# A change to a kernel

A Trainium2 kernel in Tile for eight cores. Each change is traced through the code before it is run; then its result is given, and at the end why.

## The inputs

From the reference program:

~~~python
kernel_name = 'mk_xattn_ffn_d1_seqx_r4_0d354f'
~~~

The reference program's inputs, by name, type and shape, before any split over the cores:

~~~text
x: bfloat16 [4, 512, 256]
ctx_1024: bfloat16 [4, 512, 256]
mask_Bx1x1xS2_ff0: bfloat16 [4, 1, 1, 512]
L0_xattn_W_Q: bfloat16 [16, 256, 64]
L0_xattn_W_K: bfloat16 [16, 256, 64]
L0_xattn_W_V: bfloat16 [16, 256, 64]
L0_xattn_W_O: bfloat16 [16, 64, 256]
L0_xattn_b_Q: bfloat16 [16, 64]
L0_xattn_b_K: bfloat16 [16, 64]
L0_xattn_b_V: bfloat16 [16, 64]
L0_xattn_b_O: bfloat16 [256]
L0_ffn_shared_w1: bfloat16 [512, 256]
L0_ffn_shared_w2: bfloat16 [256, 512]
L0_ffn_expert_w1: bfloat16 [8, 512, 256]
L0_ffn_expert_w2: bfloat16 [8, 256, 512]
L0_ffn_router_w: bfloat16 [8, 256]
L0_ffn_ln_gamma: bfloat16 [256]
L0_ffn_ln_beta: bfloat16 [256]
~~~

## The kernel

This version passes the check below. Lines that stand in the diff are not repeated here, as marked.

~~~python
# ... lines 1 to 7 stand in the diff
ALU = mybir.AluOpType
AX = mybir.AxisListType
ALL = ("core_a", "core_b", "hbm")
GROUPS = [list(range(8))]
# ... lines 12 to 18 stand in the diff
        "L0_ffn_shared_w1": (ALL, None),
        "L0_ffn_shared_w2": (ALL, None),
# ... lines 21 to 26 stand in the diff
    wq, wk, wv, wo = (ins["L0_xattn_W_" + c] for c in "QKVO")
    bq, bk, bv, bo = (ins["L0_xattn_b_" + c] for c in "QKVO")
    sw1, sw2 = ins["L0_ffn_shared_w1"], ins["L0_ffn_shared_w2"]
    ew1, ew2 = ins["L0_ffn_expert_w1"], ins["L0_ffn_expert_w2"]
    rw, gam, bet = ins["L0_ffn_router_w"], ins["L0_ffn_ln_gamma"], ins["L0_ffn_ln_beta"]
# ... lines 32 to 342 stand in the diff
~~~

## The check

Each version is built for the chip and then run in the instruction-level simulator with its race detector on. The run must end, and the outputs must be finite and agree with the reference within bounds. A version can fail by a data race, a semaphore race, a deadlock, NaN or inf, wrong values, a read of memory that it has not written, or a refusal by the build. The simulator fills memory that was never written with NaN and refuses most reads of bytes that still belong to an earlier tile. Tile gives a tile its slot at its first write; tiles of one tag take their slots in the order in which the code first writes them, while other ready work may be reordered; a deadlock over slots is found when the kernel is built.

## Change 1, to the kernel above

~~~diff
--- before.py
+++ after.py
@@ -1,7 +1,6 @@
 import concourse.bass as bass
 from concourse import mybir
 from concourse.masks import make_identity
-from concourse.kernels.custom_comms.mesh import tile_mesh_allgather_device
 F32 = mybir.dt.float32
 BF16 = mybir.dt.bfloat16
 ACT = mybir.ActivationFunctionType
@@ -12,7 +11,7 @@
 EPS = 1e-5
 SHIFT = 20.0
 def input_shard_spec():
-    return {
+    spec = {
         "x": (("core_a", "core_b"), None, None),
         "ctx_1024": (("core_a", "core_b"), None, None),
         "mask_Bx1x1xS2_ff0": (("core_a", "core_b"), None, None, None),
@@ -21,6 +20,11 @@
         "L0_ffn_expert_w1": (ALL, None, None),
         "L0_ffn_expert_w2": (ALL, None, None),
     }
+    for c in "QKVO":
+        spec["L0_xattn_W_" + c] = ("hbm", None, None)
+    for c in "QKV":
+        spec["L0_xattn_b_" + c] = ("hbm", None)
+    return spec
 def kernel(tc, ins, outs):
     nc = tc.nc
     x, ctx, amask = ins["x"], ins["ctx_1024"], ins["mask_Bx1x1xS2_ff0"]
@@ -32,311 +36,367 @@
     out = outs[0]
     V, S, T, G = nc.vector, nc.scalar, nc.tensor, nc.gpsimd
     par_sp = nc.sync.partition_id() % 2
-    par_g = nc.vector.partition_id() % 2
-    with (
-        tc.sbuf_pool(name="const", bufs=1) as cp,
-        tc.sbuf_pool(name="work", bufs=2) as wp,
-        tc.psum_pool(name="psw", bufs=2) as psw,
-        tc.psum_pool(name="pss", bufs=4) as pss,
-    ):
-        ctx_t = cp.tile([128, 4, 256], BF16, name="ctx_t")
-        nc.sync.dma_start(ctx_t[:], ctx[0].rearrange("(k p) m -> p k m", p=128))
-        wk_t = cp.tile([128, 2, 1024], BF16, name="wk_t")
-        for j in range(2):
-            nc.scalar.dma_start(wk_t[:, j, :].rearrange("p (h d) -> p h d", d=64), wk.rearrange("h (j p) d -> j p h d", j=2)[j])
-        x_t = cp.tile([128, 2, 256], BF16, name="x_t")
-        nc.sync.dma_start(
-            x_t[:].unsqueeze(2),
-            x[0].rearrange("(t p two) m -> p t two m", t=2, two=2)[:, :, bass.ds(par_sp, 1), :],
-        )
-        rows = cp.tile([48, 128], BF16, name="rows")
-        nc.sync.dma_start(rows[0:8, :], bq.rearrange("(c a) d -> c (a d)", a=2))
-        nc.sync.dma_start(rows[8:16, :], bk.rearrange("(c a) d -> c (a d)", a=2))
-        nc.sync.dma_start(rows[16:24, :], bv.rearrange("(c a) d -> c (a d)", a=2))
-        nc.sync.dma_start(rows[24:26, :], gam.rearrange("(c p) -> c p", p=128))
-        nc.sync.dma_start(rows[26:28, :], bet.rearrange("(c p) -> c p", p=128))
-        nc.sync.dma_start(rows[28:44, :], rw.rearrange("e (c p) -> (e c) p", p=128))
-        nc.sync.dma_start(rows[44:48, :], amask[0, 0].rearrange("a (c p) -> (a c) p", p=128))
-        wq_t = cp.tile([128, 2, 1024], BF16, name="wq_t")
-        for j in range(2):
-            nc.scalar.dma_start(wq_t[:, j, :].rearrange("p (h d) -> p h d", d=64), wq.rearrange("h (j p) d -> j p h d", j=2)[j])
-        wv_t = cp.tile([128, 2, 1024], BF16, name="wv_t")
-        for j in range(2):
-            nc.sync.dma_start(wv_t[:, j, :].rearrange("p (h d) -> p h d", d=64), wv.rearrange("h (j p) d -> j p h d", j=2)[j])
-        w1n = cp.tile([128, 4, 256], BF16, name="w1n")
-        nc.sync.dma_start(w1n[:], ew1[0].rearrange("(k p) m -> p k m", p=128))
-        w2n = cp.tile([128, 2, 512], BF16, name="w2n")
-        nc.sync.dma_start(w2n[:], ew2[0].rearrange("(k p) m -> p k m", p=128))
-        s1n = cp.tile([64, 256], BF16, name="s1n")
-        nc.sync.dma_start(s1n[:], sw1[:, :])
-        s2n = cp.tile([32, 512], BF16, name="s2n")
-        nc.sync.dma_start(s2n[:], sw2[:, :])
-        wo_t = cp.tile([128, 8, 256], BF16, name="wo_t")
-        nc.scalar.dma_start(wo_t[:], wo.rearrange("h d m -> (h d) m").rearrange("(c p) m -> p c m", p=128))
-        bo_t = cp.tile([128, 256], BF16, name="bo_t")
-        nc.sync.dma_start(bo_t[:], bo[:].unsqueeze(0).to_broadcast([128, 256]))
-        ident = cp.tile([128, 128], BF16, name="ident")
-        make_identity(nc, ident[:])
-        m2 = cp.tile([128, 64, 2], BF16, name="m2")
-        G.memset(m2[:], 1.0)
-        G.affine_select(
-            out=m2[:], in_=m2[:], compare_op=ALU.is_ge, fill=0.0, base=0,
-            pattern=[[2, 64], [1, 2]], channel_multiplier=-1,
-        )
-        msk = cp.tile([128, 64], BF16, name="msk")
-        V.tensor_copy(msk[:].unsqueeze(2), m2[:, :, bass.ds(par_g, 1)])
-        desc = cp.tile([128, 8], F32, name="desc")
-        G.iota(desc[:], pattern=[[-1, 8]], base=8, channel_multiplier=0, allow_small_or_imprecise_dtypes=True)
-        mhalf = cp.tile([128, 2], F32, name="mhalf")
-        G.memset(mhalf[:], -0.5)
-        nshift = cp.tile([128, 1], F32, name="nshift")
-        G.memset(nshift[:], -SHIFT)
-        S.preload_act_table(ACT.Exp)
-        rps = pss.tile([128, 48], BF16, tag="s", name="rps")
-        T.transpose(rps[:], rows[:], ident[0:48, 0:48])
-        vec = cp.tile([128, 48], F32, name="vec")
-        V.tensor_copy(vec[:], rps[:])
-        rwT = cp.tile([128, 16], BF16, name="rwT")
-        V.tensor_copy(rwT[:], rps[:, 28:44])
-        em = cp.tile([128, 4], F32, name="em")
-        S.activation(em[:], vec[:, 44:48], ACT.Exp)
-        cT = cp.tile([128, 2, 512], BF16, name="cT")
-        for j in range(2):
-            ps = pss.tile([128, 512], BF16, tag="s", name="ps_c")
+    pid_v = nc.vector.partition_id()
+    par_v = pid_v % 2
+    peer_v = nc.s_assert_within(pid_v + 1 - 2 * par_v, 0, 7)
+    cp_cm = tc.sbuf_pool(name="const", bufs=1)
+    wp_cm = tc.sbuf_pool(name="work", bufs=2)
+    psw_cm = tc.psum_pool(name="psw", bufs=2)
+    pss_cm = tc.psum_pool(name="pss", bufs=4)
+    with cp_cm as cp, wp_cm as wp, psw_cm as psw, pss_cm as pss:
+        wall = cp.tile([128, 8, 2048], BF16, name="wall")
+        wsh1 = cp.tile([128, 2, 512], BF16, name="wsh1")
+        wsh2 = cp.tile([128, 4, 256], BF16, name="wsh2")
+        recv = cp.tile([128, 8, 512], BF16, name="recv")
+        every = [cp.tile([128, 8, 256], BF16, name=f"every{t}") for t in range(2)]
+        with tc.collective(
+            replica_groups=GROUPS,
+            shared_outs=[wall[:], wsh1[:], wsh2[:], recv[:], every[0][:], every[1][:]],
+            sems=4,
+        ) as cc:
+            s_w, s_x, s_y0, s_y1 = cc.sems
+            ctx_t = cp.tile([128, 4, 256], BF16, name="ctx_t")
+            nc.sync.dma_start(ctx_t[:], ctx[0].rearrange("(k p) m -> p k m", p=128))
+            wk_t = cp.tile([128, 2, 512], BF16, name="wk_t")
+            wq_t = cp.tile([128, 2, 512], BF16, name="wq_t")
+            wv_t = cp.tile([128, 2, 512], BF16, name="wv_t")
+            def load_w(dst, src):
+                for j in range(2):
+                    nc.scalar.dma_start(
+                        dst[:, j, :].rearrange("p (h d) -> p h d", d=64),
+                        src.rearrange("h (j p) d -> j p h d", j=2)[j],
+                    )
+            load_w(wk_t, wk)
+            rows = cp.tile([34, 128], BF16, name="rows")
+            nc.sync.dma_start(rows[0:4, :], bk.rearrange("(c a) d -> c (a d)", a=2))
+            nc.sync.dma_start(rows[4:8, :], bq.rearrange("(c a) d -> c (a d)", a=2))
+            x_t = cp.tile([128, 2, 2, 256], BF16, name="x_t")
+            xv = x[0].rearrange("(t p two) m -> p t two m", t=2, two=2)
+            nc.sync.dma_start(x_t[:, 0].unsqueeze(2), xv[:, :, bass.ds(1 - par_sp, 1), :])
+            nc.sync.dma_start(x_t[:, 1].unsqueeze(2), xv[:, :, bass.ds(par_sp, 1), :])
+            nc.sync.dma_start(rows[8:12, :], amask[0, 0].rearrange("a (c p) -> (a c) p", p=128))
+            nc.sync.dma_start(rows[12:16, :], bv.rearrange("(c a) d -> c (a d)", a=2))
+            load_w(wq_t, wq)
+            load_w(wv_t, wv)
+            w1n = cp.tile([128, 4, 256], BF16, name="w1n")
+            nc.sync.dma_start(w1n[:], ew1[0].rearrange("(k p) m -> p k m", p=128))
+            w2n = cp.tile([128, 2, 512], BF16, name="w2n")
+            nc.sync.dma_start(w2n[:], ew2[0].rearrange("(k p) m -> p k m", p=128))
+            s1n = cp.tile([64, 256], BF16, name="s1n")
+            nc.sync.dma_start(s1n[:], sw1[:, :])
+            s2n = cp.tile([32, 512], BF16, name="s2n")
+            nc.sync.dma_start(s2n[:], sw2[:, :])
+            wo_t = cp.tile([128, 4, 256], BF16, name="wo_t")
+            nc.sync.dma_start(wo_t[:], wo.rearrange("h d m -> (h d) m").rearrange("(c p) m -> p c m", p=128))
+            bo_t = cp.tile([128, 256], BF16, name="bo_t")
+            nc.sync.dma_start(bo_t[:], bo[:].unsqueeze(0).to_broadcast([128, 256]))
+            rows2 = cp.tile([20, 128], BF16, name="rows2")
+            nc.sync.dma_start(rows2[0:2, :], gam.rearrange("(c p) -> c p", p=128))
+            nc.sync.dma_start(rows2[2:4, :], bet.rearrange("(c p) -> c p", p=128))
+            nc.sync.dma_start(rows2[4:20, :], rw.rearrange("e (c p) -> (e c) p", p=128))
+            ident = cp.tile([128, 128], BF16, name="ident")
+            make_identity(nc, ident[:])
+            mhalf = cp.tile([128, 4], F32, name="mhalf")
+            G.memset(mhalf[:], -0.5)
+            nshift = cp.tile([128, 1], F32, name="nshift")
+            G.memset(nshift[:], -SHIFT)
+            m2 = cp.tile([128, 64, 2], BF16, name="m2")
+            G.memset(m2[:], 1.0)
+            G.affine_select(
+                out=m2[:], in_=m2[:], compare_op=ALU.is_ge, fill=0.0, base=0,
+                pattern=[[2, 64], [1, 2]], channel_multiplier=-1,
+            )
+            desc = cp.tile([128, 8], F32, name="desc")
+            G.iota(desc[:], pattern=[[-1, 8]], base=8, channel_multiplier=0, allow_small_or_imprecise_dtypes=True)
+            pT0 = [cp.tile([128, 4, 256], BF16, name=f"pT0{i}") for i in range(2)]
+            pT1 = [cp.tile([128, 4, 512], BF16, name=f"pT1{i}") for i in range(2)]
+            for p in pT0 + pT1:
+                G.memset(p[:, :, 0:64], 0.0)
+            S.preload_act_table(ACT.Exp)
+            cT = cp.tile([128, 2, 512], BF16, name="cT")
+            for j in range(2):
+                ps = pss.tile([128, 512], BF16, tag="s", name="ps_c")
+                for k in range(4):
+                    T.transpose(ps[:, k * 128:(k + 1) * 128], ctx_t[:, k, j * 128:(j + 1) * 128], ident[:])
+                (V.tensor_copy if j == 0 else S.copy)(cT[:, j, :], ps[:])
+            vec = cp.tile([128, 16], F32, name="vec")
+            rps = pss.tile([128, 16], BF16, tag="s", name="rps")
+            T.transpose(rps[:], rows[0:16, :], ident[0:16, 0:16])
+            V.tensor_copy(vec[:], rps[:])
+            em = cp.tile([128, 4], F32, name="em")
+            S.activation(em[:], vec[:, 8:12], ACT.Exp)
+            KT = cp.tile([128, 4, 512], BF16, name="KT")
+            QT = cp.tile([128, 4, 512], BF16, name="QT")
+            Va = cp.tile([128, 4, 8, 65], BF16, name="Va")
             for k in range(4):
-                T.transpose(ps[:, k * 128:(k + 1) * 128], ctx_t[:, k, j * 128:(j + 1) * 128], ident[:])
-            (V.tensor_copy if j == 0 else S.copy)(cT[:, j, :], ps[:])
-        def ln_stats(src, mean, r, double):
-            st = wp.tile([128, 2, 6], F32, name="st")
-            mv = wp.tile([128, 2, 2], F32, name="mv")
-            for t in range(2):
-                V.bn_stats(st[:, t, :], src[:, t, :])
-                V.bn_aggr(mv[:, t, :], st[:, t, :])
-            V.tensor_copy(mean[:], mv[:, :, 0])
-            ve = wp.tile([128, 2], F32, name="ve")
-            if double:
-                V.tensor_scalar(ve[:], mv[:, :, 1], 1.0 + EPS, EPS * EPS, op0=ALU.mult, op1=ALU.add)
-            else:
-                V.tensor_scalar(ve[:], mv[:, :, 1], EPS, None, op0=ALU.add)
-            G.tensor_tensor(r[:], ve[:], mhalf[:], op=ALU.pow)
-        mean1 = cp.tile([128, 2], F32, name="mean1")
-        r1 = cp.tile([128, 2], F32, name="r1")
-        ln_stats(x_t, mean1, r1, False)
-        xn = cp.tile([128, 2, 256], BF16, name="xn")
-        for t in range(2):
-            V.tensor_scalar(xn[:, t, :], x_t[:, t, :], mean1[:, t:t + 1], r1[:, t:t + 1], op0=ALU.subtract, op1=ALU.mult)
-        xT = cp.tile([128, 2, 256], BF16, name="xT")
-        ps = pss.tile([128, 512], BF16, tag="s", name="ps_x")
-        for j in range(2):
-            for t in range(2):
-                T.transpose(ps[:, j * 256 + t * 128: j * 256 + (t + 1) * 128], xn[:, t, j * 128:(j + 1) * 128], ident[:])
-        V.tensor_copy(xT[:].rearrange("p j q -> p (j q)"), ps[:])
-        xb = cp.tile([128, 2, 256], F32, name="xb")
-        for t in range(2):
-            G.tensor_tensor(xb[:, t, :], x_t[:, t, :], bo_t[:], op=ALU.add)
-        KT = cp.tile([128, 8, 512], BF16, name="KT")
-        QT = cp.tile([128, 8, 256], BF16, name="QT")
-        Va = cp.tile([128, 4, 16, 65], BF16, name="Va")
-        def kproj(c2):
-            ps = psw.tile([128, 2, 512], F32, tag="w", name="ps_k")
-            for i in range(2):
-                c = 2 * c2 + i
-                for j in range(2):
-                    T.matmul(ps[:, i, :], wk_t[:, j, 128 * c:128 * c + 128], cT[:, j, :], start=(j == 0), stop=(j == 1))
-            for i in range(2):
-                c = 2 * c2 + i
-                if i == 0:
-                    V.tensor_scalar(KT[:, c, :], ps[:, i, :], vec[:, 8 + c:9 + c], None, op0=ALU.add)
+                G.tensor_copy(Va[:, k, :, 64:65].rearrange("p h o -> p (h o)"), em[:, k:k + 1].to_broadcast([128, 8]))
+            def proj(dst, w, rhs, vcol, c2):
+                ps = psw.tile([128, 2, 512], F32, tag="w", name="ps_p")
+                for i in range(2):
+                    c = 2 * c2 + i
+                    for j in range(2):
+                        T.matmul(ps[:, i, :], w[:, j, 128 * c:128 * c + 128], rhs[:, j, :], start=(j == 0), stop=(j == 1))
+                    if i == 0:
+                        V.tensor_scalar(dst[:, c, :], ps[:, i, :], vec[:, vcol + c:vcol + c + 1], None, op0=ALU.add)
+                    else:
+                        S.activation(dst[:, c, :], ps[:, i, :], ACT.Identity, bias=vec[:, vcol + c:vcol + c + 1])
+            for c2 in range(2):
+                proj(KT, wk_t, cT, 0, c2)
+            def rstd(dst, ve):
+                G.tensor_tensor(dst, ve, mhalf[:, 0:ve.shape[1]], op=ALU.pow)
+            st1 = cp.tile([128, 4, 6], F32, name="st1")
+            mv1 = cp.tile([128, 4, 2], F32, name="mv1")
+            ve1 = cp.tile([128, 4], F32, name="ve1")
+            r1 = cp.tile([128, 4], F32, name="r1")
+            xn = cp.tile([128, 4, 256], BF16, name="xn")
+            xT = cp.tile([128, 2, 512], BF16, name="xT")
+            for i in range(4):
+                V.bn_stats(st1[:, i, :], x_t[:, i // 2, i % 2, :])
+                V.bn_aggr(mv1[:, i, :], st1[:, i, :])
+            V.tensor_scalar(ve1[:], mv1[:, :, 1], EPS, None, op0=ALU.add)
+            rstd(r1[:], ve1[:])
+            for i in range(4):
+                V.tensor_scalar(xn[:, i, :], x_t[:, i // 2, i % 2, :], mv1[:, i, 0:1], r1[:, i:i + 1], op0=ALU.subtract, op1=ALU.mult)
+            for j in range(2):
+                ps = pss.tile([128, 512], BF16, tag="s", name="ps_x")
+                for i in range(4):
+                    T.transpose(ps[:, i * 128:(i + 1) * 128], xn[:, i, j * 128:(j + 1) * 128], ident[:])
+                (V.tensor_copy if j == 0 else S.copy)(xT[:, j, :], ps[:])
+            for c2 in range(2):
+                proj(QT, wq_t, xT, 4, c2)
+            for k2 in range(2):
+                ps = psw.tile([128, 2, 512], F32, tag="w", name="ps_v")
+                for i in range(2):
+                    k = 2 * k2 + i
+                    for j in range(2):
+                        T.matmul(ps[:, i, :], cT[:, j, k * 128:(k + 1) * 128], wv_t[:, j, :], start=(j == 0), stop=(j == 1))
+                    src = ps[:, i, :].rearrange("p (h d) -> p h d", d=64)
+                    if i == 0:
+                        S.activation(Va[:, k, :, 0:64], src, ACT.Copy, scale=em[:, k:k + 1])
+                    else:
+                        V.tensor_scalar(Va[:, k, :, 0:64], src, em[:, k:k + 1], None, op0=ALU.mult)
+            snd = cp.tile([128, 2304], BF16, name="snd")
+            junk = cp.tile([128, 512], BF16, name="junk")
+            def quant(src, rows_, n, w, name, on_act):
+                sc = cp.tile([128, n], F32, name=name + "sc")
+                hs = cp.tile([128, 2, n], F32, name=name + "hs")
+                if on_act:
+                    for i in range(n):
+                        S.activation(junk[0:rows_, 0:w], src[:, i, :], ACT.Abs, accum_out=sc[0:rows_, i:i + 1])
                 else:
-                    S.activation(KT[:, c, :], ps[:, i, :], ACT.Identity, bias=vec[:, 8 + c:9 + c])
-        def qproj(c4):
-            ps = psw.tile([128, 4, 256], F32, tag="w", name="ps_q")
-            for i in range(4):
-                c = 4 * c4 + i
-                for j in range(2):
-                    T.matmul(ps[:, i, :], wq_t[:, j, 128 * c:128 * c + 128], xT[:, j, :], start=(j == 0), stop=(j == 1))
-            for i in range(4):
-                c = 4 * c4 + i
-                V.tensor_scalar(QT[:, c, :], ps[:, i, :], vec[:, c:c + 1], None, op0=ALU.add)
-        def vproj(k):
-            ps = psw.tile([128, 2, 512], F32, tag="w", name="ps_v")
-            for g in range(2):
-                for j in range(2):
-                    T.matmul(ps[:, g, :], cT[:, j, k * 128:(k + 1) * 128], wv_t[:, j, 512 * g:512 * g + 512], start=(j == 0), stop=(j == 1))
-            src = ps[:].rearrange("p g (h d) -> p (g h) d", d=64)
-            if k % 2 == 0:
-                S.activation(Va[:, k, :, 0:64], src, ACT.Copy, scale=em[:, k:k + 1])
-            else:
-                V.tensor_scalar(Va[:, k, :, 0:64], src, em[:, k:k + 1], None, op0=ALU.mult)
-        for k in range(4):
-            G.tensor_copy(Va[:, k, :, 64:65].rearrange("p h o -> p (h o)"), em[:, k:k + 1].to_broadcast([128, 16]))
-        for c2 in range(4):
-            kproj(c2)
-        for c4 in range(2):
-            qproj(c4)
-        for k in range(4):
-            vproj(k)
-        snd = cp.tile([128, 2304], BF16, name="snd")
-        def quant(src, rows_, n, w, name):
-            sc = wp.tile([128, n], F32, name=name + "sc")
-            V.tensor_reduce(sc[0:rows_], src, axis=AX.X, op=ALU.add, apply_absolute_value=True)
-            hs = wp.tile([128, n], F32, name=name + "hs")
-            nh = wp.tile([128, n], F32, name=name + "nh")
-            V.tensor_scalar(sc[0:rows_], sc[0:rows_], 1.0 / w, 1e-5, op0=ALU.mult, op1=ALU.max)
-            V.tensor_scalar(hs[0:rows_], sc[0:rows_], 0.5, None, op0=ALU.mult)
-            V.tensor_scalar(nh[0:rows_], sc[0:rows_], -0.5, None, op0=ALU.mult)
-            a = wp.tile([128, n, w], BF16, name=name + "a")
-            b = wp.tile([128, n, w], BF16, name=name + "b")
-            for i in range(n):
-                V.tensor_scalar(a[0:rows_, i, :], src[:, i, :], hs[0:rows_, i:i + 1], sc[0:rows_, i:i + 1], op0=ALU.is_gt, op1=ALU.mult)
-                V.tensor_scalar(b[0:rows_, i, :], src[:, i, :], nh[0:rows_, i:i + 1], sc[0:rows_, i:i + 1], op0=ALU.is_lt, op1=ALU.mult)
-            V.tensor_tensor(a[0:rows_], a[0:rows_], b[0:rows_], op=ALU.subtract)
-            return a
-        q1 = quant(w1n[:], 128, 4, 256, "q1")
-        ps = pss.tile([128, 1024], BF16, tag="s", name="ps_w1")
-        for d in range(2):
-            for f in range(4):
-                T.transpose(ps[:, d * 512 + f * 128: d * 512 + (f + 1) * 128], q1[:, f, d * 128:(d + 1) * 128], ident[:])
-        V.tensor_copy(snd[:, 0:1024], ps[:])
-        q2 = quant(w2n[:], 128, 2, 512, "q2")
-        ps = pss.tile([128, 1024], BF16, tag="s", name="ps_w2")
-        for f in range(4):
-            for d in range(2):
-                T.transpose(ps[:, f * 256 + d * 128: f * 256 + (d + 1) * 128], q2[:, d, f * 128:(f + 1) * 128], ident[:])
-        V.tensor_copy(snd[:, 1024:2048], ps[:])
-        p1 = quant(s1n[:].unsqueeze(1), 64, 1, 256, "p1")
-        p2 = quant(s2n[:].unsqueeze(1), 32, 1, 512, "p2")
-        ps = pss.tile([128, 256], BF16, tag="s", name="ps_sh")
-        for d in range(2):
-            T.transpose(ps[:, d * 64:(d + 1) * 64], p1[0:64, 0, d * 128:(d + 1) * 128], ident[0:64, 0:64])
-        for f in range(4):
-            T.transpose(ps[:, 128 + f * 32: 128 + (f + 1) * 32], p2[0:32, 0, f * 128:(f + 1) * 128], ident[0:32, 0:32])
-        V.tensor_copy(snd[:, 2048:2304], ps[:])
-        wall = cp.tile([128, 8, 2048], BF16, name="wall")
-        wsh1 = cp.tile([128, 2, 8, 64], BF16, name="wsh1")
-        wsh2 = cp.tile([128, 4, 8, 32], BF16, name="wsh2")
-        tile_mesh_allgather_device(tc, wsh1[:].rearrange("p d r f -> p d (r f)"), snd[:, 2048:2176].rearrange("p (d f) -> p d f", d=2), "R p d f -> S p d (R f)", replica_groups=GROUPS)
-        tile_mesh_allgather_device(tc, wsh2[:].rearrange("p d r f -> p d (r f)"), snd[:, 2176:2304].rearrange("p (d f) -> p d f", d=4), "R p d f -> S p d (R f)", replica_groups=GROUPS)
-        tile_mesh_allgather_device(tc, wall[:], snd[:, 0:2048], "R p f -> S p R f", replica_groups=GROUPS)
-        z = cp.tile([128, 2, 16, 64], BF16, name="z")
-        lsum = cp.tile([128, 2, 16], F32, name="lsum")
-        def attend(quad):
-            pT = wp.tile([128, 4, 640], BF16, name="pT")
-            lo = psw.tile([128, 2, 512], F32, tag="w", name="ps_lo")
-            for pr in range(2):
-                c = 2 * quad + pr
-                ps = psw.tile([128, 2, 512], F32, tag="w", name="ps_s")
-                for k, o, n in ((0, 0, 256), (1, 256, 192), (3, 448, 64), (2, None, 128)):
-                    for a in range(2):
-                        dst = ps[:, a, o:o + n] if o is not None else lo[:, a, pr * 128:(pr + 1) * 128]
-                        T.matmul(dst, KT[64 * a:64 * a + 64, c, k * 128:(k + 1) * 128], QT[64 * a:64 * a + 64, c, 256 - n:256], start=True, stop=True)
-                S.activation(pT[:, 2 * pr:2 * pr + 2, 0:512], ps[:], ACT.Exp, bias=nshift[:, 0:1], scale=0.125)
-            S.activation(
-                pT[:, :, 512:640].rearrange("p (r a) q -> p a r q", a=2),
-                lo[:, :, 0:256].rearrange("p a (r q) -> p a r q", r=2),
-                ACT.Exp, bias=nshift[:, 0:1], scale=0.125,
-            )
-            for o in (0, 256, 448, 512):
-                G.tensor_tensor(
-                    pT[:, :, o:o + 64], pT[:, :, o:o + 64],
-                    msk[:].unsqueeze(1).to_broadcast([128, 4, 64]), op=ALU.mult,
-                )
-            for t in range(2):
+                    V.tensor_reduce(sc[0:rows_], src, axis=AX.X, op=ALU.add, apply_absolute_value=True)
+                V.tensor_scalar(sc[0:rows_], sc[0:rows_], 1.0 / w, 1e-5, op0=ALU.mult, op1=ALU.max)
+                V.tensor_scalar(hs[0:rows_, 0], sc[0:rows_], 0.5, None, op0=ALU.mult)
+                V.tensor_scalar(hs[0:rows_, 1], sc[0:rows_], -0.5, None, op0=ALU.mult)
+                a = cp.tile([128, n, w], BF16, name=name + "a")
+                b = cp.tile([128, n, w], BF16, name=name + "b")
+                for i in range(n):
+                    V.tensor_scalar(a[0:rows_, i, :], src[:, i, :], hs[0:rows_, 0, i:i + 1], sc[0:rows_, i:i + 1], op0=ALU.is_gt, op1=ALU.mult)
+                    V.tensor_scalar(b[0:rows_, i, :], src[:, i, :], hs[0:rows_, 1, i:i + 1], sc[0:rows_, i:i + 1], op0=ALU.is_lt, op1=ALU.mult)
+                    (G if n > 1 else V).tensor_tensor(a[0:rows_, i, :], a[0:rows_, i, :], b[0:rows_, i, :], op=ALU.subtract)
+                return a
+            q1 = quant(w1n[:], 128, 4, 256, "q1", True)
+            q2 = quant(w2n[:], 128, 2, 512, "q2", True)
+            p1 = quant(s1n[:].unsqueeze(1), 64, 1, 256, "p1", False)
+            p2 = quant(s2n[:].unsqueeze(1), 32, 1, 512, "p2", False)
+            def quant_t():
+                ps = pss.tile([128, 1024], BF16, tag="s", name="ps_w1")
+                for d in range(2):
+                    for f in range(4):
+                        T.transpose(ps[:, d * 512 + f * 128: d * 512 + (f + 1) * 128], q1[:, f, d * 128:(d + 1) * 128], ident[:])
+                V.tensor_copy(snd[:, 0:1024], ps[:])
+                ps = pss.tile([128, 1024], BF16, tag="s", name="ps_w2")
+                for f in range(4):
+                    for d in range(2):
+                        T.transpose(ps[:, f * 256 + d * 128: f * 256 + (d + 1) * 128], q2[:, d, f * 128:(f + 1) * 128], ident[:])
+                V.tensor_copy(snd[:, 1024:2048], ps[:])
+                ps = pss.tile([128, 256], BF16, tag="s", name="ps_sh")
+                for d in range(2):
+                    T.transpose(ps[:, d * 64:(d + 1) * 64], p1[0:64, 0, d * 128:(d + 1) * 128], ident[0:64, 0:64])
+                for f in range(4):
+                    T.transpose(ps[:, 128 + f * 32: 128 + (f + 1) * 32], p2[0:32, 0, f * 128:(f + 1) * 128], ident[0:32, 0:32])
+                V.tensor_copy(snd[:, 2048:2304], ps[:])
+                inc = cc.remote_dma_broadcast_einops(
+                    wsh1[:], snd[:, 2048:2176].rearrange("p (d f) -> p d f", d=2), remote_sem=s_w, repeat="R p d f -> S p d (R f)")
+                inc += cc.remote_dma_broadcast_einops(
+                    wsh2[:], snd[:, 2176:2304].rearrange("p (d f) -> p d f", d=4), remote_sem=s_w, repeat="R p d f -> S p d (R f)")
+                inc += cc.remote_dma_broadcast_einops(wall[:], snd[:, 0:2048], remote_sem=s_w, repeat="R p f -> S p R f")
+                cc.wait_inc(s_w, inc, acquire=[wall[:], wsh1[:], wsh2[:]])
+            msk = cp.tile([128, 2, 64], BF16, name="msk")
+            V.tensor_copy(msk[:, 0, :].unsqueeze(2), m2[:, :, bass.ds(1 - par_v, 1)])
+            V.tensor_copy(msk[:, 1, :].unsqueeze(2), m2[:, :, bass.ds(par_v, 1)])
+            z = cp.tile([128, 2, 2, 8, 64], BF16, name="z")
+            rl = cp.tile([128, 2, 2, 8], F32, name="rl")
+            KB = (((1, 64, 64), (0, 128, 128)), ((3, 64, 64), (2, 128, 128), (1, 256, 128), (0, 384, 128)))
+            def scores(s, t, q, pT):
+                if t == 0:
+                    ps = psw.tile([128, 2, 512], F32, tag="w", name="ps_s")
+                for pr in range(2):
+                    c = 2 * q + pr
+                    if t == 1:
+                        ps = psw.tile([128, 2, 512], F32, tag="w", name="ps_s")
+                    base = 192 * pr if t == 0 else 0
+                    q1_ = 256 * s + 128 * (t + 1)
+                    for k, o, n in KB[t]:
+                        for a in range(2):
+                            T.matmul(
+                                ps[:, a, base + o - 64:base + o - 64 + n],
+                                KT[64 * a:64 * a + 64, c, k * 128:(k + 1) * 128],
+                                QT[64 * a:64 * a + 64, c, q1_ - n:q1_], start=True, stop=True)
+                    if t == 1:
+                        S.activation(pT[:, 2 * pr:2 * pr + 2, 64:512], ps[:, :, 0:448], ACT.Exp, bias=nshift[:, 0:1], scale=0.125)
+                if t == 0:
+                    S.activation(
+                        pT[:, :, 64:256].rearrange("p (r a) q -> p a r q", a=2),
+                        ps[:, :, 0:384].rearrange("p a (r q) -> p a r q", r=2),
+                        ACT.Exp, bias=nshift[:, 0:1], scale=0.125)
+                pv = pT[:, :, 64:192].rearrange("p h (b q) -> p h b q", b=2)
+                V.tensor_tensor(pv, pv, msk[:, s, :].unsqueeze(1).unsqueeze(1).to_broadcast([128, 4, 2, 64]), op=ALU.mult)
+            def values(s, t, q, pT):
                 po = pss.tile([128, 4, 65], F32, tag="s", name="ps_o")
                 for i in range(4):
-                    h = 4 * quad + i
-                    if t == 0:
-                        blocks = ((0, 0, 128, 0), (1, 256, 64, 64))
-                    else:
-                        blocks = ((0, 128, 128, 0), (1, 320, 128, 0), (2, 512, 128, 0), (3, 448, 64, 64))
-                    for bi, (k, o, m, po0) in enumerate(blocks):
-                        T.matmul(po[po0:po0 + m, i, :], pT[:, i, o:o + m], Va[:, k, h, :], start=(bi == 0), stop=(bi == len(blocks) - 1), skip_group_check=True)
-                V.tensor_copy(lsum[:, t, 4 * quad:4 * quad + 4], po[:, :, 64])
-                rl = wp.tile([128, 4], F32, name="rl")
-                V.reciprocal(rl[:], lsum[:, t, 4 * quad:4 * quad + 4])
-                V.tensor_tensor(z[:, t, 4 * quad:4 * quad + 4, :], po[:, :, 0:64], rl[:].unsqueeze(2).to_broadcast([128, 4, 64]), op=ALU.mult)
-        for quad in range(4):
-            attend(quad)
-        zT = cp.tile([128, 8, 256], BF16, name="zT")
-        x1 = cp.tile([128, 2, 256], F32, name="x1")
-        for g in range(2):
-            ps = pss.tile([128, 4, 256], BF16, tag="s", name="ps_z")
-            for i in range(4):
-                c = 4 * g + i
-                for t in range(2):
-                    T.transpose(ps[:, i, t * 128:(t + 1) * 128], z[:, t, 2 * c:2 * c + 2, :], ident[:])
-            for i in range(4):
-                c = 4 * g + i
-                V.tensor_scalar(zT[:, c, :], ps[:, i, :], vec[:, 16 + c:17 + c], None, op0=ALU.add)
-        for t in range(2):
-            po = pss.tile([128, 256], F32, tag="s", name="ps_wo")
-            for c in range(8):
-                T.matmul(po[:], zT[:, c, t * 128:(t + 1) * 128], wo_t[:, c, :], start=(c == 0), stop=(c == 7))
-            V.tensor_tensor(x1[:, t, :], po[:], xb[:, t, :], op=ALU.add)
-        mean2 = cp.tile([128, 2], F32, name="mean2")
-        r2 = cp.tile([128, 2], F32, name="r2")
-        ln_stats(x1, mean2, r2, True)
-        hn = cp.tile([128, 2, 256], BF16, name="hn")
-        for t in range(2):
-            V.tensor_scalar(hn[:, t, :], x1[:, t, :], mean2[:, t:t + 1], r2[:, t:t + 1], op0=ALU.subtract, op1=ALU.mult)
-        ps = pss.tile([128, 2, 256], BF16, tag="s", name="ps_h")
-        for d in range(2):
-            for t in range(2):
-                T.transpose(ps[:, d, t * 128:(t + 1) * 128], hn[:, t, d * 128:(d + 1) * 128], ident[:])
-        hT = cp.tile([128, 2, 256], BF16, name="hT")
-        for d in range(2):
-            V.tensor_scalar(hT[:, d, :], ps[:, d, :], vec[:, 24 + d:25 + d], vec[:, 26 + d:27 + d], op0=ALU.mult, op1=ALU.add)
-        pl = pss.tile([128, 2, 8], F32, tag="s", name="ps_l")
-        for t in range(2):
-            for d in range(2):
-                T.matmul(pl[:, t, :], hT[:, d, t * 128:(t + 1) * 128], rwT[:, bass.ds(d, 8, 2)], start=(d == 0), stop=(d == 1))
-        nmx = cp.tile([128, 2], F32, name="nmx")
-        lg = cp.tile([128, 2, 8], F32, name="lg")
-        V.tensor_copy(lg[:], pl[:])
-        V.tensor_reduce(nmx[:], lg[:], axis=AX.X, op=ALU.max, negate=True)
-        ex = cp.tile([128, 2, 8], F32, name="ex")
-        sm = cp.tile([128, 2], F32, name="sm")
-        oh = cp.tile([128, 2, 8], F32, name="oh")
-        mo = cp.tile([128, 2], F32, name="mo")
-        gate = cp.tile([128, 2, 8], F32, name="gate")
-        for t in range(2):
-            S.activation(ex[:, t, :], lg[:, t, :], ACT.Exp, bias=nmx[:, t:t + 1], accum_out=sm[:, t:t + 1])
-        V.reciprocal(sm[:], sm[:])
-        for t in range(2):
-            V.tensor_scalar(oh[:, t, :], lg[:, t, :], nmx[:, t:t + 1], None, op0=ALU.add)
-        V.scalar_tensor_tensor(oh[:], oh[:], 0.0, desc[:].unsqueeze(1).to_broadcast([128, 2, 8]), op0=ALU.is_ge, op1=ALU.mult)
-        V.tensor_reduce(mo[:], oh[:], axis=AX.X, op=ALU.max)
-        for t in range(2):
-            V.tensor_scalar(gate[:, t, :], oh[:, t, :], mo[:, t:t + 1], sm[:, t:t + 1], op0=ALU.is_equal, op1=ALU.mult)
-        every = cp.tile([128, 2, 8, 256], BF16, name="every")
-        yb = cp.tile([128, 2, 256], BF16, name="yb")
-        for t in range(2):
-            hq = [hT[:, d, t * 128:(t + 1) * 128] for d in range(2)]
-            for e in range(9):
+                    for bi, (k, o, n) in enumerate(KB[t]):
+                        o = o + n - 128
+                        T.matmul(po[:, i, :], pT[:, i, o:o + 128], Va[:, k, 4 * q + i, :], start=(bi == 0), stop=(bi == len(KB[t]) - 1))
+                r = rl[:, s, t, 4 * q:4 * q + 4]
+                V.reciprocal(r, po[:, :, 64])
+                V.tensor_tensor(z[:, s, t, 4 * q:4 * q + 4, :], po[:, :, 0:64], r.unsqueeze(2).to_broadcast([128, 4, 64]), op=ALU.mult)
+            zT = cp.tile([128, 2, 2, 4, 128], BF16, name="zT")
+            bvo = cp.tile([128, 256], F32, name="bvo")
+            xb = cp.tile([128, 2, 256], F32, name="xb")
+            spart = cp.tile([128, 2, 256], BF16, name="spart")
+            x1 = cp.tile([128, 2, 256], F32, name="x1")
+            def out_proj(s, t):
+                ps = pss.tile([128, 4, 128], BF16, tag="s", name="ps_z")
+                for c in range(4):
+                    T.transpose(ps[:, c, :], z[:, s, t, 2 * c:2 * c + 2, :], ident[:])
+                V.tensor_copy(zT[:, s, t], ps[:])
+                po = pss.tile([128, 256], F32, tag="s", name="ps_wo")
+                for c in range(4):
+                    T.matmul(po[:], zT[:, s, t, c, :], wo_t[:, c, :], start=(c == 0), stop=(c == 3))
+                if s == 0:
+                    V.tensor_tensor(spart[:, t, :], po[:], bvo[:], op=ALU.add)
+                else:
+                    V.tensor_tensor(x1[:, t, :], po[:], xb[:, t, :], op=ALU.add)
+            vec2 = cp.tile([128, 4], F32, name="vec2")
+            rwT = cp.tile([128, 16], BF16, name="rwT")
+            hT = cp.tile([128, 2, 2, 128], BF16, name="hT")
+            gate = cp.tile([128, 2, 8], F32, name="gate")
+            def ffn_in(t):
+                st = wp.tile([128, 6], F32, name="st")
+                mv = wp.tile([128, 2], F32, name="mv")
+                ve = wp.tile([128, 1], F32, name="ve")
+                r2 = wp.tile([128, 1], F32, name="r2")
+                V.bn_stats(st[:], x1[:, t, :])
+                V.bn_aggr(mv[:], st[:])
+                V.tensor_scalar(ve[:], mv[:, 1:2], 1.0 + EPS, EPS * EPS, op0=ALU.mult, op1=ALU.add)
+                rstd(r2[:], ve[:])
+                hn = wp.tile([128, 256], BF16, name="hn")
+                V.tensor_scalar(hn[:], x1[:, t, :], mv[:, 0:1], r2[:, 0:1], op0=ALU.subtract, op1=ALU.mult)
+                ps = pss.tile([128, 2, 128], BF16, tag="s", name="ps_h")
+                for d in range(2):
+                    T.transpose(ps[:, d, :], hn[:, d * 128:(d + 1) * 128], ident[:])
+                for d in range(2):
+                    V.tensor_scalar(hT[:, t, d, :], ps[:, d, :], vec2[:, d:d + 1], vec2[:, 2 + d:3 + d], op0=ALU.mult, op1=ALU.add)
+            def route(t):
+                pl = pss.tile([128, 8], F32, tag="s", name="ps_l")
+                for d in range(2):
+                    T.matmul(pl[:], hT[:, t, d, :], rwT[:, bass.ds(d, 8, 2)], start=(d == 0), stop=(d == 1))
+                mx = wp.tile([128, 1], F32, name="mx")
+                dl = wp.tile([128, 8], F32, name="dl")
+                th = wp.tile([128, 8], F32, name="th")
+                sm = wp.tile([128, 1], F32, name="sm")
+                oh = wp.tile([128, 8], F32, name="oh")
+                mo = wp.tile([128, 1], F32, name="mo")
+                V.tensor_reduce(mx[:], pl[:], axis=AX.X, op=ALU.max)
+                V.tensor_scalar(dl[:], pl[:], mx[:, 0:1], None, op0=ALU.subtract)
+                S.activation(th[:], dl[:], ACT.Tanh, scale=0.5)
+                V.tensor_scalar(th[:], th[:], -0.5, 0.5, op0=ALU.mult, op1=ALU.add)
+                V.reciprocal(th[:], th[:])
+                V.tensor_reduce(sm[:], th[:], axis=AX.X, op=ALU.add)
+                V.tensor_scalar(sm[:], sm[:], -8.0, None, op0=ALU.add)
+                V.reciprocal(sm[:], sm[:])
+                V.scalar_tensor_tensor(oh[:], dl[:], 0.0, desc[:], op0=ALU.is_ge, op1=ALU.mult)
+                V.tensor_reduce(mo[:], oh[:], axis=AX.X, op=ALU.max)
+                V.tensor_scalar(oh[:], oh[:], mo[:, 0:1], None, op0=ALU.is_equal)
+                V.tensor_scalar(gate[:, t, :], oh[:], sm[:, 0:1], None, op0=ALU.mult)
+            units = [(s, t, q) for s in range(2) for t in range(2) for q in range(2)]
+            bufs = {}
+            cnt = [0, 0]
+            def start(u):
+                s, t, q = units[u]
+                pT = (pT0, pT1)[t][cnt[t] % 2]
+                cnt[t] += 1
+                bufs[u] = pT
+                scores(s, t, q, pT)
+            start(0)
+            for u, (s, t, q) in enumerate(units):
+                if u + 1 < 8:
+                    start(u + 1)
+                values(s, t, q, bufs[u])
+                if u == 1:
+                    quant_t()
+                if u == 0:
+                    bvb = cp.tile([128, 4, 128], BF16, name="bvb")
+                    for c in range(4):
+                        G.tensor_copy(bvb[:, c, :], vec[:, 12 + c:13 + c].to_broadcast([128, 128]))
+                    po = pss.tile([128, 256], F32, tag="s", name="ps_bv")
+                    for c in range(4):
+                        T.matmul(po[:], bvb[:, c, :], wo_t[:, c, :], start=(c == 0), stop=(c == 3))
+                    V.tensor_copy(bvo[:], po[:])
+                    rps = pss.tile([128, 20], BF16, tag="s", name="rps2")
+                    T.transpose(rps[:], rows2[0:20, :], ident[0:20, 0:20])
+                    V.tensor_copy(vec2[:], rps[:, 0:4])
+                    V.tensor_copy(rwT[:], rps[:, 4:20])
+                    bb = cp.tile([128, 256], F32, name="bb")
+                    G.tensor_tensor(bb[:], bo_t[:], bvo[:], op=ALU.add)
+                    for tt in range(2):
+                        G.tensor_tensor(xb[:, tt, :], x_t[:, 1, tt, :], bb[:], op=ALU.add)
+                if q == 1:
+                    out_proj(s, t)
+                if u == 3:
+                    inc = cc.remote_dma_broadcast_einops(recv[:], spart[:].rearrange("p t m -> p (t m)"), remote_sem=s_x, repeat="R p f -> S p R f")
+                    cc.wait_inc(s_x, inc, acquire=[recv[:]])
+                if s == 1 and q == 1:
+                    V.tensor_tensor(x1[:, t, :], x1[:, t, :], recv[:, bass.ds(peer_v, 1), t * 256:(t + 1) * 256].rearrange("p o m -> p (o m)"), op=ALU.add)
+                    if t == 1:
+                        S.preload_act_table(ACT.Silu)
+                    ffn_in(t)
+                    route(t)
+            yb = cp.tile([128, 2, 256], BF16, name="yb")
+            def up(t, e):
                 ph = psw.tile([128, 4, 128], F32, tag="w", name="ps_h1")
                 for f in range(4):
                     for d in range(2):
                         if e == 0:
-                            w = wsh1[:, d, 2 * f:2 * f + 2, :]
+                            w = wsh1[:, d, f * 128:(f + 1) * 128]
                         else:
                             w = wall[:, e - 1, d * 512 + f * 128: d * 512 + (f + 1) * 128]
-                        T.matmul(ph[:, f, :], w, hq[d], start=(d == 0), stop=(d == 1))
+                        T.matmul(ph[:, f, :], w, hT[:, t, d, :], start=(d == 0), stop=(d == 1))
                 h1 = wp.tile([128, 4, 128], BF16, name="h1", bufs=3)
                 S.activation(h1[:], ph[:], ACT.Silu)
+                return h1
+            def down(t, e, h1):
                 po = pss.tile([128, 256], F32, tag="s", name="ps_eo")
                 for f in range(4):
-                    if e == 0:
-                        w = wsh2[:, f]
-                    else:
-                        w = wall[:, e - 1, 1024 + f * 256: 1024 + (f + 1) * 256]
+                    w = wsh2[:, f, :] if e == 0 else wall[:, e - 1, 1024 + f * 256: 1024 + (f + 1) * 256]
                     T.matmul(po[:], h1[:, f, :], w, start=(f == 0), stop=(f == 3))
                 if e == 0:
                     V.tensor_tensor(x1[:, t, :], po[:], x1[:, t, :], op=ALU.add)
                 else:
                     dst = yb if e == 8 else x1
                     V.scalar_tensor_tensor(dst[:, t, :], po[:], gate[:, t, e - 1:e], x1[:, t, :], op0=ALU.mult, op1=ALU.add)
-            tile_mesh_allgather_device(tc, every[:, t], yb[:, t, :], "R p f -> S p R f", replica_groups=GROUPS)
-            nc.sync.dma_start(
-                out.rearrange("b (t p two) m -> t p b two m", t=2, two=2)[t],
-                every[:, t].rearrange("p (b two) m -> p b two m", two=2),
-            )
+            steps = [(t, e) for t in range(2) for e in range(9)]
+            h1 = up(*steps[0])
+            for i, (t, e) in enumerate(steps):
+                nxt = up(*steps[i + 1]) if i + 1 < len(steps) else None
+                down(t, e, h1)
+                h1 = nxt
+                if e == 8:
+                    sem = (s_y0, s_y1)[t]
+                    inc = cc.remote_dma_broadcast_einops(every[t][:], yb[:, t, :], remote_sem=sem, repeat="R p f -> S p R f")
+                    cc.wait_inc(sem, inc, acquire=[every[t][:]])
+                    nc.sync.dma_start(
+                        out.rearrange("b (t p two) m -> t p b two m", t=2, two=2)[t],
+                        every[t][:].rearrange("p (b two) m -> p b two m", two=2),
+                    )
~~~

### Trace

1. Hunks in order.
   - The imports drop `tile_mesh_allgather_device`.
   - The shard spec splits the Q, K, V, O weights and the Q, K, V biases over "hbm".
   - `par_v` and `peer_v` appear. The pools keep their buffer counts.
   - `wall`, `wsh1`, `wsh2`, `recv` and two `every` tiles become `shared_outs` of one collective with four semaphores.
   - Loads shrink to eight heads; `x_t` holds both parities; `rows` is split into `rows` and `rows2`.
   - Projections use 512 queries; `quant` takes its sum on ScalarE and its subtract on GpSimd.
   - `scores` and `values` use zero-padded `pT0`/`pT1`. `out_proj` yields a partial for the peer and one for itself.
   - `route` replaces Exp by Tanh. The experts are pipelined as `up`/`down`.

2. Does the head split match `pid % 2`? `ALL` ends in "hbm", and the output view `every ... "p (b two) m"` takes rank = 2b + two. So hbm is the low bit, and a pair shares one batch of `x`. For pid 4, par is 0 and peer is 5; for pid 5, peer is 5+1-2=4. Each pair member holds eight of the sixteen heads. The mapping agrees.

3. Do the smaller shapes fit? `load_w` fills 8·64=512 columns. Local `bk` gives four rows, so rows 0:4 are bk, 4:8 bq, 8:12 mask and 12:16 bv. The transpose reads `rows[0:16, :]` only, so unwritten rows 16:34 are not read. `proj` uses columns 0 and 4, `em` uses 8:12, and `bvb` uses 12+c. `wo_t` holds 512 rows as 4·128. `rows2` has gam 0:2, bet 2:4 and router 4:20, matching `vec2[:, d]`, `vec2[:, 2 + d]` and `rwT`. Every index closes.

4. Query order: `xn` block i takes `x_t[:, i // 2, i % 2, :]`, so `xT` columns are 256s+128t. In `scores`, `q1_ = 256 * s + 128 * (t + 1)`; s=1, t=0 gives 384, with columns 256:384 for n=128. s=0 is the peer's parity by `1 - par_sp`, and `msk[:, 0]` uses `1 - par_v`. These agree.

5. Score regions. At t=0, pr=0 puts k=1 at 0:64 and k=0 at 64:192; pr=1 adds 192 and ends at 384. At t=1 the pieces are 0:64, 64:192, 192:320 and 320:448. Each `a` has its own 512-column fp32 bank. Could the two K=64 row tiles collide in a bank? The Trainium skill's PSUM page forbids different row tiles in one bank × quadrant at once. Here a=0 always lands in the first bank of the pair and a=1 in the second, so the destination index closes it.

6. Exp widths: t=0 writes `pT[:, :, 64:256]`, 192 columns, viewed [128,2,2,192] on both sides; head order r·2+a matches 4q+2pr+a. t=1 writes 448 columns to 64:512.

7. Who writes pT columns 0:64? `G.memset(p[:, :, 0:64], 0.0)` covers all four buffers, and no later line writes there. In `values`, `o = o + n - 128` gives for t=0: k=1 reads 0:128 and k=0 reads 128:256; for t=1: 0, 128, 256 and 384. The first matmul covers all 128 rows with zeros in the first half. No unwritten byte is read.

8. Mask: `pT[:, :, 64:192]` as two blocks of 64. For t=0, k=1 keys start at 128 and its queries start at position 128+par; k=0's first 64 queries start at par. For t=1 the same holds at 384 and 256. `m2` keeps 2q+two ≥ p. The mask operand has three free dimensions (4, 2, 64), which a tensor_tensor pattern can hold.

9. Accumulation in `po[:, i, :]`: four groups share one bank (1040 bytes). Does a later `start` spoil an earlier group? The skill's PSUM page says `first_mm` clears bits, not data, and each group finishes before the next i begins. Sums survive. The denominator includes key 0 for every query, so the reciprocal is finite.

10. Reuse of pT: units 0,1 take `pT0[0]`, `pT0[1]`; units 2,3 take `pT1`; units 4,5 return to `pT0`. `start(4)` follows `values(2)` in code, after `values(0)`. Same-tile dependencies order the rewrite.

11. PSUM slots: `psw` has two slots of two banks and `pss` four of one, eight banks in all. The largest "s" tile is 1024 bf16, 2048 bytes. `up` runs one step ahead of `down`: two `ph` and at most two `h1` of three. Each w slot is freed by ScalarE or VectorE work that does not depend on a later slot. No cycle forms. SBUF is led by `wall` at 32 KiB, with `recv` and the `every` tiles 8 KiB each; far from full.

12. Semaphores: `s_w` gets three broadcasts, their `inc` values are summed, and one wait takes the total, acquiring all three targets. Could a partial set satisfy it? Only the full sum does. `s_x`, `s_y0` and `s_y1` each have one broadcast and one wait, so no wait shares increments with another round. All cores run the same order: the data of the weight send comes only from local `quant` work, and that of the partial send only from local attention. No circular wait appears. The internals of the collective are not printed.

13. Sources under broadcast: `snd` regions are written once; `spart` is complete for t=0 and t=1 when u==3 sends it, after `out_proj(0, 1)`; `yb[:, t, :]` is written at e==8, and the other t uses another slice. No source is overwritten.

14. Is the first read of `bvo` and `xb` late enough? u==0 writes both; `out_proj(0, 0)` runs at u==1. Bias total: `xb` holds x+bo+local bvo, and the received partial carries the peer's bvo. `recv` at rank peer holds the peer's s=0 part, which is this core's parity. Sum is correct.

15. `quant`: ScalarE Abs with `accum_out` fills fp32 `sc` columns; `junk` is overwritten in order and never read. GpSimd subtract touches SBUF only. `wsh1` is [128,2,512] with 8·64, and `wsh2` [128,4,256] with 8·32; the indices in `up` and `down` match.

16. `route`: 0.5-0.5·tanh(d/2) is 1/(1+e^d); the reciprocal is 1+e^d; the sum over eight less 8 is the sum of e^d, at least about 1 since the maximum has d=0. The gate is 1/sum, the winning softmax value. No division by zero.

17. Forecast: no fault followed from the lines. The riskiest access is the dynamic read `recv[:, bass.ds(peer_v, 1), ...]`, closed by `cc.wait_inc(s_x, inc, acquire=[recv[:]])` before it. The residual doubt is the unprinted collective builder and the extra bf16 rounding of `spart`. A pass is expected.

Verdict before the run: it passes the check (chance of passing: 77 in 100).

### Result

The version passed the check.

## Why change 1 passed

A near version read memory that it had not written, or went out of bounds:

~~~text
concourse.bass_interp.WorkerFailure: Worker process crashed during simulation: 1 (exit code 1), 2 (exit code 1), 3 (exit code 1), 4 (exit code 1), 5 (exit code 1), 6 (exit code 1), 7 (exit code 1), 8 (exit code 1)
Worker 1 raised RuntimeError: Attempt to read data for sbuf tensor bvo_368 (id: 68) accessed memory that's uninitialized
(The other workers' errors are in this exception's `raised`, and on stderr.)
~~~

From that version to this one:

~~~diff
--- before.py
+++ after.py
@@ -337,5 +337,5 @@
                 if u == 1:
                     quant_t()
-                if u == 2:
+                if u == 0:
                     bvb = cp.tile([128, 4, 128], BF16, name="bvb")
                     for c in range(4):
~~~

The place most easily broken is the first read of `bvo`. `out_proj(0, t)` executes `V.tensor_tensor(spart[:, t, :], po[:], bvo[:], op=ALU.add)`, and it is called under `if q == 1:`. The units run (0,0,0), (0,0,1), (0,1,0) and so on, so the first call comes at u == 1.

In the passing version the block under `if u == 0:` writes `bvo` with `V.tensor_copy(bvo[:], po[:])` one unit earlier. The write of `bvo` needs only `vec` and `wo_t`, and the rest of the block reads `rows2`, `ident`, `bo_t` and `x_t`; all are written in code before the loop, so the block can stand there.

In the near version the same block stood under `if u == 2:`. Then `out_proj(0, 0)` at u == 1 was written before any write of `bvo`. Tile builds a read-after-write edge from the order of the code, so a read that stands earlier in the code is not made to wait for a later write. The message names exactly that tile: "sbuf tensor bvo_368 ... uninitialized". The two versions differ only in that condition.

The deciding rule comes from the code order and the message: a tile must be written before its first read in program order. `xb` was safe in both versions, since it is first read at u == 5, as were `vec2` and `rwT`, first read after `out_proj(1, 0)`.

The trace in hindsight. The forecast was right. Step 14 decided it: u==0 writes `bvo` and `out_proj(0, 0)` reads it at u==1, which is the line the near version moved. Step 17 instead names the `recv` read as riskiest; its `acquire=[recv[:]]` closes it, because `wait_inc` makes this core's later reads of that buffer wait for the count.

Step 11 has a false number: each `every` tile is [128, 8, 256] in BF16, which is 4 KiB per partition and not 8 KiB. Its conclusion that SBUF is far from full stands. Steps 1 and 15 are too broad: only `q1` and `q2` take the sum on ScalarE and the subtract on GpSimd, while `p1` and `p2` do both on VectorE. Neither slip touches the verdict.

The result settles the step 17 doubts on the collective and on `spart` rounding in the simulator; the chip is not run.

To carry over. When a block that fills a constant tile sits under a loop-index condition, list the first iteration that reads each tile it writes and check that the block is written in an earlier one, or ahead of that read in the same one.
